# A change to a kernel

A Trainium2 kernel in raw Bass. Each change is traced through the code before it is run; then its result is given, and at the end why.

## The inputs

From the reference program:

~~~python
kernel_name = 'mk_perceiver_d1_seqx_r4_1ae3d5'
~~~

The reference program's inputs, by name, type and shape:

~~~text
x: float32 [2, 64, 256]
ctx_1024: float32 [2, 1024, 256]
L0_xattn_Wq: float32 [256, 1024]
L0_xattn_Wkv: float32 [256, 2048]
L0_xattn_null_key: float32 [64]
L0_xattn_null_value: float32 [64]
L0_xattn_Wout: float32 [1024, 256]
L0_xattn_bout: float32 [256]
L0_attn_Wq: float32 [256, 256]
L0_attn_Wk: float32 [256, 256]
L0_attn_Wv: float32 [256, 512]
L0_attn_Wg: float32 [256, 512]
L0_attn_Wgk1: float32 [256, 16]
L0_attn_Wgk2: float32 [16, 256]
L0_attn_bgk2: float32 [256]
L0_attn_Wo: float32 [512, 256]
L0_attn_g_norm_weight: float32 [128]
L0_ffn_wg: float32 [256, 8]
L0_ffn_fc1_w: float32 [8, 1024, 256]
L0_ffn_fc1_b: float32 [8, 1024]
L0_ffn_fc2_w: float32 [8, 1024, 256]
L0_ffn_fc2_b: float32 [8, 256]
L0_ffn_ln_gamma: float32 [256]
L0_ffn_ln_beta: float32 [256]
~~~

## The kernel

This version passes the check below. Parts that the changes do not touch are left out, as marked.

~~~python
from contextlib import ExitStack
import numpy as np
import concourse.bass as bass
from concourse import mybir
F32 = mybir.dt.float32
F32R = mybir.dt.float32r
BF16 = mybir.dt.bfloat16
F16 = mybir.dt.float16
U32 = mybir.dt.uint32
ALU = mybir.AluOpType
ACT = mybir.ActivationFunctionType
AX = mybir.AxisListType
P = 128
B, S, D = 2, 64, 256
NK = 1024
H, DH = 16, 64
INNER = H * DH
DC = D // P
CK = 256
NC = NK // CK
KT = CK // P
G = 2
HG = H // G
PG = HG // 2
NPAIR = H // 2
PK = PG // KT
LH, LDK, LDV, LR = 4, 64, 128, 16
UNIT = 1024.0
SCORE_SCALE = DH ** -0.5 / UNIT ** 2
LEVELS = [32, 16, 8, 4, 2, 1]
NL = len(LEVELS)
GATE_NORM = 16.0
E, FH = 8, 1024
FC = FH // P
N_TOK = B * S
CAP = 2 * int(1.25 * ((N_TOK + E - 1) // E))
SLOTS = 64
LN_EPS = 1e-5
GATE_EPS = 1.1920929e-07
assert B * S == P and CAP <= SLOTS
C_EYE, C_ONES, C_STRICT, C_IOTA8, C_FIRST, C_MASK, C_DECAY, C_SLOT = 0, 128, 256, 384, 392, 400, 784, 1552
C_WIDTH = C_SLOT + E * SLOTS
# ... lines 43 to 50 left out
    for n, half in enumerate(LEVELS):
        block, right = t // (2 * half), t // half % 2 == 1
# ... lines 53 to 56 left out
        u, at = t[:, None], t[None, :]
# ... lines 58 to 62 left out
def block_kernel(nc, a, out):
    with ExitStack() as whole:
        def sem(name):
            return whole.enter_context(nc.semaphore(name))
        def alloc(stack, name, shape, dt=F32):
            return stack.enter_context(nc.sbuf_tensor(name, shape, dt))
        ps = whole.enter_context(nc.psum_tensor("ps", [P, 8, 512], F32))
        def keep(name, shape, dt=F32):
            return alloc(whole, name, shape, dt)
        const = keep("const", [P, C_WIDTH])
        eye = const[:, C_EYE:C_EYE + P]
# ... lines 74 to 86 left out
        xnT = keep("xnT", [P, DC, P])
# ... lines 88 to 92 left out
        w_lq = keep("w_lq", [P, DC, LH * LDK])
        w_lk = keep("w_lk", [P, DC, LH * LDK])
        w_lv = keep("w_lv", [P, DC, LH * LDV])
        w_lg = keep("w_lg", [P, DC, LH * LDV])
# ... lines 97 to 113 left out
        NE = 4
# ... lines 115 to 138 left out
        lin = ExitStack()
        lqT = alloc(lin, "lqT", [P, 2, 2, P])
        lkT = alloc(lin, "lkT", [P, 2, P])
        lowT = alloc(lin, "lowT", [32, P])
        gate = alloc(lin, "gate", [P, 4, LH * LDK])
        lv = alloc(lin, "lv", [P, LH * LDV])
        silu = alloc(lin, "silu", [P, 2, LH * LDV])
        decay = alloc(lin, "decay", [P, 2, NL, P])
        kx = alloc(lin, "kx", [P, 2, NL, P])
        qx = alloc(lin, "qx", [P, 2, NL, 2, 64])
        att = alloc(lin, "att", [P, LH, P])
        lo = alloc(lin, "lo", [P, 3, LH * LDV])
        loT = decay[:, 0, 0:LH]
        lstat = alloc(lin, "lstat", [P, 4, LH])
        lin.close()
        moe = whole
        top = alloc(moe, "top", [P, E])
        top_idx = alloc(moe, "top_idx", [P, E], U32)
        below = alloc(moe, "below", [P, E])
# ... lines 158 to 240 left out
        qk_psum = sem("qk_psum")
        qk_ready = sem("qk_ready")
        v_psum = sem("v_psum")
        v_ready = sem("v_ready")
        g_psum = sem("g_psum")
        gln_ready = sem("gln_ready")
        g_ready = sem("g_ready")
        dec_psum = sem("dec_psum")
        dec_ready = sem("dec_ready")
        gtanh_ready = sem("gtanh_ready")
        kx_ready = sem("kx_ready")
        kx_pool = sem("kx_pool")
        gain_ready = sem("gain_ready")
        own_psum = sem("own_psum")
        qx_ready = sem("qx_ready")
        lev_psum = sem("lev_psum")
        att_ready = sem("att_ready")
# ... lines 258 to 290 left out
        NU = len(units)
        STEPS = NU * KT
        AHEAD = KT + 1
        def mix_bank(half, g):
            return 2 * half + g
        K_BANK, S_BANK = 4, 6
        NULL_BANK = (3, 0)
        Y_BANK = (2, 5)
        def den_bank(g):
            return (4, 6)[g]
        def value_bank(g):
            return (5, 7)[g]
        def w_k_piece(w, i):
            return w[:, i // KT, :, (i % KT) * PK * P:(i % KT + 1) * PK * P]
        block = whole.enter_context(nc.Block())
        @block.sync
        def _(sp):
            def load_ctxT(n):
                if n >= 2:
                    if n == 2:
                        sp.wait_ge(first_ready, 1)
                    else:
                        sp.wait_ge(ctxT_ready, n - 2)
                cols = slice(n * CK, (n + 1) * CK)
                sp.dma_start(stage_t[:, n % 2], a["ctxT"][:, cols].rearrange("(c p) n -> p c n", p=P)).then_inc(ld_ctxT[n], 16)
            def load_ctx(n):
                if n >= 2:
                    sp.wait_ge(ctx_ready, n - 1)
                rows = slice(n * CK, (n + 1) * CK)
                sp.dma_start(stage_n[:, n % 2], a["ctx"][rows].rearrange("(t p) d -> p t d", p=P)).then_inc(ld_ctx[n], 16)
            def load_wk(i):
                sp.dma_start(w_k_piece(w_k_stage, i),
                             a["Wkv"][:, i * PK * P:(i + 1) * PK * P].rearrange("(c p) n -> p c n", p=P)).then_inc(ld_wk[i], 16)
            def chunked(name, p=P):
                return a[name].rearrange("(c p) n -> p c n", p=p)
            def in_each_row(name):
                return a[name].rearrange("(o d) -> o d", o=1).broadcast_to([P, a[name].shape[0]])
# ... lines 328 to 348 left out
            def spread_queries(g):
                sp.wait_ge(q_low, g + 1)
                for r in range(2):
                    for half in range(2):
                        sp.dma_start(q_two[64 * half:64 * half + 64, g, r],
                                     q_split[64 * r:64 * r + 64, g]).then_inc(ld_q[g], 16)
# ... lines 355 to 366 left out
            sp.dma_start(w_lv[:], chunked("lWv")).then_inc(ld_lin, 16)
            sp.dma_start(w_lg[:], chunked("lWg")).then_inc(ld_lin, 16)
            sp.dma_start(w_lo[:], chunked("lWo")).then_inc(ld_lin, 16)
            sp.dma_start(w_gk1[:], chunked("Wgk1")).then_inc(ld_lin, 16)
# ... lines 371 to 392 left out
        def _(pool):
            nc.gpsimd.memset(warmer[:], 0.5).then_inc(warmer_ready, 1)
            nc.gpsimd.memset(minus_half[:], -0.5).then_inc(half_ready, 1)
            pool.wait_ge(half_ready, 1)
            def low_part(dst, full, high):
                return nc.gpsimd.tensor_tensor(dst, full, high.bitcast(F32), ALU.subtract)
            def low_wk(i):
                pool.wait_ge(wk_high, i + 1)
                low_part(w_k_piece(w_k_l, i), w_k_piece(w_k_stage, i), w_k_piece(w_k_h, i)).then_inc(wk_ready[i], 1)
            def low_ctxT(n):
                pool.wait_ge(ctxT_high, n)
                low_part(ctxT_l[:, n % 2], stage_t[:, n % 2], ctxT_h[:, n % 2]).then_inc(ctxT_ready, 1)
            def low_ctx(n):
                pool.wait_ge(ctx_high, n + 1)
                low_part(ctx_l[:, n % 2], stage_n[:, n % 2], ctx_h[:, n % 2]).then_inc(ctx_ready, 1)
            for n in range(3):
                pool.wait_ge(var_ready, n + 1)
                nc.gpsimd.tensor_tensor(stat[:, n, 9:10], stat[:, n, 8:9], minus_half[:, 0:1], ALU.pow).then_inc(rstd_ready, 1)
                if n == 0:
                    nc.gpsimd.memset(ex_sum[:], 0.0).then_inc(zero_ready, 1)
                    low_wk(2)
                    low_wk(3)
                    low_ctxT(1)
                    pool.wait_ge(zero_ready, 1)
                    pool.wait_ge(ctxT_ready, 1)
                    pool.wait_ge(null_ready, 2)
                    for r in range(2):
                        row = slice(64 * r, 64 * r + 1)
                        heads = ex_sum[row].rearrange("p (j r) b q -> p r j (b q)", r=2)[:, r]
                        nc.gpsimd.tensor_copy(heads, null_ex[row]).then_inc(null_sums, 1)
                    pool.wait_ge(null_sums, 2)
                    low_ctx(0)
                    for n in range(1, B * NC):
                        low_ctx(n)
                        if n + 1 < B * NC:
                            low_ctxT(n + 1)
                    pool.wait_ge(ld_null_v, 16)
                    nc.gpsimd.tensor_scalar(null_ex[:], null_ex[:], null_v[:], None, ALU.mult).then_inc(null_values, 1)
                    pool.wait_ge(ld_const, 16)
                    nc.gpsimd.tensor_copy(strict_b[:], strict).then_inc(triangle_ready, 1)
                    nc.gpsimd.tensor_copy(ones_b[:], ones).then_inc(triangle_ready, 1)
                    pool.wait_ge(wo_psum, 1)
                    nc.gpsimd.memset(lowT[:], 1.0).then_inc(zero_ready, 1)
                    nc.gpsimd.memset(lqT[:], 0.0).then_inc(zero_ready, 1)
                if n == 1:
                    pool.wait_ge(qk_ready, 3)
                    for pair, first, last in ((1, 0, 4), (0, 4, NL), (1, 4, NL)):
                        pool.wait_ge(dec_ready, 2 if first == 0 else 3)
                        nc.gpsimd.tensor_tensor(kx[:, pair, first:last], decay[:, pair, first:last],
                                                lkT[:, pair].unsqueeze(1).broadcast_to([P, last - first, P]),
                                                ALU.mult).then_inc(kx_pool, 1)
                    pool.wait_ge(ms_ready, 1)
                    nc.gpsimd.tensor_tensor(lstat[:, 2], lstat[:, 1], minus_half[:], ALU.pow).then_inc(lr_ready, 1)
                if n == 2:
                    nc.gpsimd.memset(hT[:], 0.0).then_inc(zero_ready, 1)
            pool.wait_ge(var_ready, 4)
            nc.gpsimd.tensor_tensor(stat[:, 3, 9:10], stat[:, 3, 8:9], minus_half[:, 0:1], ALU.pow).then_inc(rstd_ready, 1)
        @block.scalar
        def _(act):
            seq = [0]
            def link(ins):
                seq[0] += 1
                ins.then_inc(act_seq, 1)
                act.wait_ge(act_seq, seq[0])
            def copy(dst, src, done):
                nc.scalar.activation(dst, src, ACT.Copy).then_inc(done, 1)
            def split_wk(i):
                act.wait_ge(ld_wk[i], 16)
                copy(w_k_piece(w_k_h, i), w_k_piece(w_k_stage, i), wk_high)
            def keys_tanh(kp):
# ... lines 463 to 469 left out
                for r in range(2):
                    rows = slice(64 * r, 64 * r + 64)
                    nc.scalar.activation(keys[rows, u % 2, PK * i:PK * (i + 1), r],
                                         full[rows].rearrange("p (j n) -> p j n", j=PK), ACT.Copy,
                                         scale=UNIT).then_inc(k_high, 1)
            split_wk(0)
            act.wait_ge(ld_ctxT[0], 16)
# ... lines 477 to 481 left out
            for j in range(2):
                act.wait_ge(q_psum, j + 1)
                src = ps[:, 1 + j].rearrange("p (j t) -> p j t", t=P)
                nc.scalar.activation(qT[:, 4 * j:4 * j + 4], src, ACT.Tanh).then_inc(q_tanh, 1)
                split_wk(2 + j)
            keys_tanh(1)
            for j in range(2):
                act.wait_ge(null_psum, j + 1)
                nc.scalar.activation(null_ex[:, 4 * j:4 * j + 4], ps[:, NULL_BANK[j]].rearrange("p (j t) -> p j t", t=P),
                                     ACT.Exp, scale=DH ** -0.5).then_inc(null_ready, 1)
            keys_tanh(2)
            for s in range(STEPS):
# ... lines 494 to 498 left out
                nc.scalar.activation(ex_h[:, r], full, ACT.Exp, scale=SCORE_SCALE)
                nc.scalar.activation(full, full, ACT.Exp, scale=SCORE_SCALE).then_inc(e_ready, 1)
                if s + AHEAD < STEPS:
                    keys_tanh(s + AHEAD)
# ... lines 503 to 508 left out
            act.wait_ge(xnT_psum, 2)
            copy(xnT[:], ps[:, 0, 0:DC * P].rearrange("p (c t) -> p c t", c=DC), xnT_ready)
            act.wait_ge(logit_psum, 1)
            link(nc.scalar.activation(gate[:, 0], ps[:, 3, D:2 * D], ACT.Abs))
            link(nc.scalar.activation(gate[:, 1], gate[:, 0], ACT.Exp, scale=-1.0))
            nc.scalar.activation(gate[:, 2], gate[:, 1], ACT.Ln, bias=1.0).then_inc(gln_ready, 1)
            for pair in range(2):
                act.wait_ge(dec_psum, pair + 1)
                nc.scalar.activation(decay[:, pair, 0:4], ps[:, 6 + pair].rearrange("p (l t) -> p l t", t=P), ACT.Exp,
                                     scale=1.0 / GATE_NORM).then_inc(dec_ready, 1)
            act.wait_ge(dec_psum, 3)
            nc.scalar.activation(decay[:, :, 4:NL], ps[:, 2].rearrange("p (j l t) -> p j l t", j=2, t=P), ACT.Exp,
                                 scale=1.0 / GATE_NORM).then_inc(dec_ready, 1)
            act.preload_act_table_set("exp_and_others")
            act.wait_ge(v_psum, 1)
            copy(lv[:], ps[:, 4], v_ready)
            act.wait_ge(g_psum, 1)
            nc.scalar.activation(silu[:, 0], ps[:, 5], ACT.Tanh, scale=0.5).then_inc(gtanh_ready, 1)
            for h in range(LH):
                act.wait_ge(lo_psum, h // 2 + 1)
# ... lines 529 to 536 left out
            act.wait_ge(below_ready, 1)
            nc.scalar.activation(top_exp[:], below[:], ACT.Exp, accum_out=gate_sum[:, 0:1]).then_inc(top_exp_ready, 1)
            act.wait_ge(xd_psum, 1)
            copy(xd[:, :, 0:P], ps[:, 6, 0:DC * P].rearrange("p (c n) -> p c n", c=DC), xd_ready)
            for n in range(E // 2):
# ... lines 542 to 549 left out
                for half in range(2):
# ... lines 551 to 553 left out
                    nc.scalar.activation(ht[:, 4 * half:4 * half + 4], hu[:, 4 * half:4 * half + 4], ACT.Tanh,
                                         scale=0.5).then_inc(ht_ready, 1)
                if n == 0:
                    act.wait_ge(gatedT_psum, 1)
                    copy(gatedT[:], ps[:, 3].rearrange("p (n t) -> p n t", t=P), gatedT_ready)
        @block.vector
        def _(dve):
            V = nc.vector
            seq = [0]
            def link(ins):
                seq[0] += 1
                ins.then_inc(dve_seq, 1)
                dve.wait_ge(dve_seq, seq[0])
            def norm_stats(n, src):
                link(V.bn_stats(stat[:, n, 0:6], src))
                link(V.bn_aggr(stat[:, n, 6:8], stat[:, n, 0:6]))
                V.tensor_scalar(stat[:, n, 8:9], stat[:, n, 7:8], LN_EPS, None, ALU.add).then_inc(var_ready, 1)
            def normalise(n, dst, src):
                dve.wait_ge(rstd_ready, n + 1)
                return V.tensor_scalar(dst, src, stat[:, n, 6:7], stat[:, n, 9:10], ALU.subtract, ALU.mult)
            def low_part(dst, full, high):
                return V.tensor_tensor(dst, full, high.bitcast(F32), ALU.subtract)
            def split_wk(i):
                dve.wait_ge(wk_high, i + 1)
                low_part(w_k_piece(w_k_l, i), w_k_piece(w_k_stage, i), w_k_piece(w_k_h, i)).then_inc(wk_ready[i], 1)
            def high_ctxT(n):
                dve.wait_ge(ld_ctxT[n], 16)
                if n >= 2:
                    dve.wait_ge(k_psum, G * KT * (n - 1))
                V.tensor_copy(ctxT_h[:, n % 2], stage_t[:, n % 2]).then_inc(ctxT_high, 1)
            def high_ctx(n):
                dve.wait_ge(ld_ctx[n], 16)
                if n >= 2:
                    dve.wait_ge(mix_done, G * KT * (n - 1))
                V.tensor_copy(ctx_h[:, n % 2], stage_n[:, n % 2]).then_inc(ctx_high, 1)
            def split_queries(g):
                dve.wait_ge(q_tanh, g + 1)
                full = qT[:, PG * g:PG * (g + 1)]
                V.tensor_scalar(q_split[:, g, 0], full, UNIT, None, ALU.mult).then_inc(q_high, 1)
                dve.wait_ge(q_high, g + 1)
                V.scalar_tensor_tensor(out=q_split[:, g, 1], in0=full, scalar=UNIT, in1=q_split[:, g, 0], op0=ALU.mult,
                                       op1=ALU.subtract).then_inc(q_low, 1)
            def low_keys(kp):
                u, i = divmod(kp, KT)
                for r in range(2):
                    mine, other = slice(64 * r, 64 * r + 64), slice(64 - 64 * r, 128 - 64 * r)
                    dve.wait_ge(k_high, 2 * kp + r + 1)
                    V.scalar_tensor_tensor(out=keys[other, u % 2, PK * i:PK * (i + 1), r],
                                           in0=ps[mine, K_BANK + kp % 2].rearrange("p (j n) -> p j n", j=PK), scalar=UNIT,
                                           in1=keys[mine, u % 2, PK * i:PK * (i + 1), r], op0=ALU.mult,
                                           op1=ALU.subtract).then_inc(k_ready, 1)
            def evacuate(u):
                b, c, g = units[u]
                dve.wait_ge(mix_done, KT * (u + 1))
                for half in range(DC):
                    V.tensor_copy(mixT[:, half, HG * g:HG * (g + 1), b, :],
                                  ps[:, mix_bank(half, g)].rearrange("p (h q) -> p h q", q=S)).then_inc(mixT_ready, 1)
            def add_to_sum(s):
                b, c, g = units[s // KT]
                total = ex_sum[:, HG * g:HG * (g + 1), b, :]
                if s == 0:
                    dve.wait_ge(null_sums, 2)
                else:
                    dve.wait_ge(esum_ready, s)
                V.tensor_tensor(total, total, ps[:, S_BANK + s % 2].rearrange("p (h q) -> p h q", q=S),
                                ALU.add).then_inc(esum_ready, 1)
# ... lines 620 to 625 left out
            dve.wait_ge(xnT_psum, 1)
            V.tensor_copy(xnT[:], ps[:, 0, 0:DC * P].rearrange("p (c t) -> p c t", c=DC)).then_inc(xnT_ready, 1)
            split_wk(1)
            split_queries(0)
# ... lines 630 to 663 left out
            for g in range(G):
# ... lines 665 to 668 left out
                dve.wait_ge(share_ready, g + 1)
                V.tensor_tensor(mine, mine, share[:, g], ALU.mult).then_inc(o_ready, 1)
            dve.wait_ge(wo_psum, 1)
            norm_stats(1, ps[:, 2, 0:D])
            normalise(1, xn[:], ps[:, 2, 0:D]).then_inc(xn_ready, 1)
            V.tensor_copy(x1[:], ps[:, 2, 0:D]).then_inc(x1_ready, 1)
            dve.wait_ge(low_psum, 1)
            dve.wait_ge(zero_ready, 3)
            V.tensor_copy(lowT[0:LR], ps[0:LR, 3, 0:P]).then_inc(low_ready, 1)
            dve.wait_ge(qk_psum, 1)
            qk = ps[:, 1].rearrange("p (w j t) -> p w j t", w=2, j=2)
            def scaled_queries(r):
                rows = slice(64 * r, 64 * r + 64)
                V.tensor_scalar(lqT[rows, :, r, :], qk[rows, 0], LDK ** -0.5, None, ALU.mult).then_inc(qk_ready, 1)
            scaled_queries(0)
            dve.wait_ge(gln_ready, 1)
            V.scalar_tensor_tensor(out=gate[:, 3], in0=ps[:, 3, D:2 * D], scalar=0.0, in1=gate[:, 2], op0=ALU.min,
                                   op1=ALU.subtract).then_inc(g_ready, 1)
            scaled_queries(1)
            V.tensor_copy(lkT[:], qk[:, 1]).then_inc(qk_ready, 1)
            dve.wait_ge(qk_ready, 3)
            def decayed_queries(pair, levels):
                for n in levels:
                    half = LEVELS[n]
                    right = lqT[:, pair].rearrange("p r (m w l) -> p r m w l", w=2, l=half)[:, :, :, 1, :]
                    dec = decay[:, pair, n].rearrange("p (m w l) -> p m w l", w=2, l=half)[:, :, 1, :]
                    dec = dec.unsqueeze(1).broadcast_to([P, 2, 64 // half, half])
                    V.tensor_tensor(qx[:, pair, n].rearrange("p r (m l) -> p r m l", l=half), right, dec,
                                    ALU.mult).then_inc(qx_ready, 1)
            dve.wait_ge(dec_ready, 1)
            V.tensor_tensor(kx[:, 0, 0:4], decay[:, 0, 0:4], lkT[:, 0].unsqueeze(1).broadcast_to([P, 4, P]),
                            ALU.mult).then_inc(kx_ready, 1)
            decayed_queries(0, range(4))
            dve.wait_ge(dec_ready, 2)
            decayed_queries(1, range(4))
            dve.wait_ge(dec_ready, 3)
            for pair in range(2):
                decayed_queries(pair, range(4, NL))
            dve.wait_ge(own_psum, 1)
            for pair in range(2):
                V.tensor_tensor(att[:, 2 * pair:2 * pair + 2], ps[:, 0, 256 * pair:256 * pair + 256].rearrange("p (h t) -> p h t", t=P),
                                eye.unsqueeze(1).broadcast_to([P, 2, P]), ALU.mult).then_inc(att_ready, 1)
            for n, half in enumerate(LEVELS):
                dve.wait_ge(lev_psum, 1 + n // 2)
                for pair in range(2):
                    at = 256 * (n % 2) + 128 * pair
                    src = ps[:, (1, 6, 7)[n // 2], at:at + 128].rearrange("p (h m l) -> p h m l", h=2, l=half)
                    mask = const[:, C_MASK + 64 * n:C_MASK + 64 * n + 64].bitcast(U32).rearrange("p (m l) -> p m l", l=half)
                    mask = mask.unsqueeze(1).broadcast_to([P, 2, 64 // half, half])
                    dst = att[:, 2 * pair:2 * pair + 2].rearrange("p h (m w l) -> p h m w l", w=2, l=half)[:, :, :, 1, :]
                    dve.wait_ge(att_ready, 2 * n + pair + 1)
                    V.copy_predicated(dst, mask, src).then_inc(att_ready, 1)
            dve.wait_ge(gtanh_ready, 1)
            link(V.scalar_tensor_tensor(out=silu[:, 1], in0=silu[:, 0], scalar=1.0, in1=ps[:, 5], op0=ALU.add,
                                        op1=ALU.mult))
            V.tensor_tensor(lo[:, 1].rearrange("p (h d) -> p h d", d=LDV),
                            silu[:, 1].rearrange("p (h d) -> p h d", d=LDV),
                            gnorm[:].unsqueeze(1).broadcast_to([P, LH, LDV]), ALU.mult).then_inc(gain_ready, 1)
            dve.wait_ge(sq_ready, 4)
            V.tensor_scalar(lstat[:, 1], lstat[:, 0], 4.0 / LDV, 4.0 * LN_EPS, ALU.mult, ALU.add).then_inc(ms_ready, 1)
            dve.wait_ge(lr_ready, 1)
            dve.wait_ge(gain_ready, 1)
            for h in range(LH):
                V.scalar_tensor_tensor(out=lo[:, 2, h * LDV:(h + 1) * LDV],
                                       in0=ps[:, 2 + h // 2, (h % 2) * LDV:(h % 2 + 1) * LDV],
                                       scalar=lstat[:, 2, h:h + 1], in1=lo[:, 1, h * LDV:(h + 1) * LDV],
                                       op0=ALU.mult, op1=ALU.mult).then_inc(lo_ready, 1)
            dve.wait_ge(lw_psum, 1)
            norm_stats(2, ps[:, 4, 0:D])
# ... lines 738 to 746 left out
            V.tensor_tensor(pick[:], iota8.unsqueeze(1).broadcast_to([P, 2, E]),
                            top_idx[:, 0:2].unsqueeze(2).broadcast_to([P, 2, E]), ALU.is_equal).then_inc(pick_ready, 1)
            V.tensor_scalar(below[:], top[:], top[:, 0:1], None, ALU.subtract).then_inc(below_ready, 1)
            dve.wait_ge(loc_psum, 1)
            places = ps[:, 2, 0:2 * E].rearrange("p (k e) -> p k e", k=2)
# ... lines 752 to 759 left out
            def one_hot(cols):
                link(V.tensor_scalar(onehot[:, cols], slot_no[:, cols], slot[:, 0:1], None, ALU.is_equal))
                V.scalar_tensor_tensor(out=onehot[:, cols], in0=slot_no[:, cols], scalar=slot[:, 1:2],
                                       in1=onehot[:, cols].bitcast(F32), op0=ALU.is_equal, op1=ALU.add).then_inc(oh_ready, 1)
# ... lines 764 to 773 left out
            def gated_one_hot():
                for k in range(2):
                    ins = V.tensor_scalar(gated[:, k], slot_no, slot[:, k:k + 1], gates[:, k:k + 1], ALU.is_equal,
                                          ALU.mult)
                link(ins)
                V.tensor_tensor(gated[:, 0], gated[:, 0], gated[:, 1], ALU.add).then_inc(gated_ready, 1)
            dve.wait_ge(zero_ready, 4)
            def bias_and_silu(n):
                for half in range(2):
# ... lines 783 to 787 left out
                    V.tensor_tensor(hu[:, chunks],
                                    ps[:, 6 + half].rearrange("p (c e s) -> p c e s", c=4, e=2)[:, :, :, 0:CAP],
                                    bias.broadcast_to([P, 4, 2, CAP]), ALU.add).then_inc(hu_ready, 1)
                for half in range(2):
                    chunks = slice(4 * half, 4 * half + 4)
# ... lines 793 to 797 left out
            def rows_out(n):
                dve.wait_ge(y_psum, n + 1)
                if n >= 2:
                    dve.wait_ge(c_psum, n - 1)
                V.scalar_tensor_tensor(out=ysb[:, n % 2], in0=ps[:, Y_BANK[n % 2], 0:D], scalar=0.5, in1=b2[:, n],
                                       op0=ALU.mult, op1=ALU.add).then_inc(y_ready, 1)
# ... lines 804 to 821 left out
        def _(pe):
            MM = nc.tensor.matmul
            def warm(n, bank):
                for _ in range(n):
                    MM(ps[:, bank], warmer[:, 0:P], warmer[:], start=True, stop=True)
            def transpose_xn(n):
                pe.wait_ge(xn_ready, n + 1)
                for c in range(DC):
                    last = nc.tensor.transpose(ps[:, 0, c * P:(c + 1) * P], xn[:, c * P:(c + 1) * P], eye)
                last.then_inc(xnT_psum, 1)
            def split_product(dst, lhs, rhs, start, stop):
                parts = [(0, 0), (0, 1), (1, 0)]
                for m, (i, j) in enumerate(parts):
                    last = MM(dst, lhs[i], rhs[j], start=start and m == 0, stop=stop and m == len(parts) - 1)
                return last
# ... lines 837 to 884 left out
            def denominators(g):
                pe.wait_ge(esum_ready, STEPS - (G - 1 - g) * KT)
                for j in range(PG):
                    for r in range(2):
                        h = HG * g + 2 * j + r
                        last = MM(ps[64 * r:64 * r + 64, den_bank(g), j * P:(j + 1) * P], ones[:, 0:DH],
                                  ex_sum[:, h].rearrange("p b q -> p (b q)"), start=True, stop=True)
                last.then_inc(den_psum, 1)
            def values(g):
                pe.wait_ge(mixT_ready, G * DC)
                pe.wait_ge(mixT_last, DC * (g + 1))
                pe.wait_ge(ld_wv, 32)
                for j in range(PG):
                    for half in range(DC):
                        for r in range(2):
                            h = HG * g + 2 * j + r
                            last = MM(ps[64 * r:64 * r + 64, value_bank(g), j * P:(j + 1) * P],
                                      w_v[:, half, h * DH:(h + 1) * DH],
                                      mixT[:, half, h].rearrange("p b q -> p (b q)"), start=half == 0,
                                      stop=half == DC - 1)
                last.then_inc(o_psum, 1)
            def output(g):
                if g == 0:
                    pe.wait_ge(x0_ready, 1)
                    pe.wait_ge(mixT_last, DC)
                    MM(ps[:, 2, 0:D], eye, x0[:], start=True, stop=False)
                pe.wait_ge(o_ready, g + 1)
                for n in range(4 * g, 4 * g + 4):
                    last = MM(ps[:, 2, 0:D], mixedT[:, n], w_out[:, n], start=False, stop=n == FC - 1)
                if g == G - 1:
                    last.then_inc(wo_psum, 1)
# ... lines 916 to 933 left out
            for j in range(2):
                MM(ps[:, NULL_BANK[j]], null_kt[:], qT[:, 4 * j:4 * j + 4].rearrange("p j t -> p (j t)"), start=True,
                   stop=True).then_inc(null_psum, 1)
            project_keys(2)
            LAG = 2
# ... lines 939 to 951 left out
            denominators(1)
            weighted_sum(STEPS - 1)
            values(0)
            values(1)
            output(0)
            output(1)
            warm(4, 7)
            transpose_xn(1)
            pe.wait_ge(xnT_ready, 2)
            pe.wait_ge(ld_lin, 16 * 8)
            pe.wait_ge(ld_const, 16)
            for c in range(DC):
                last = MM(ps[0:LR, 3, 0:P], w_gk1[:, c], xnT[:, c], start=c == 0, stop=c == DC - 1)
            last.then_inc(low_psum, 1)
            def queries_or_keys(w, weight):
                for j in range(2):
                    for c in range(DC):
                        last = MM(ps[:, 1, (2 * w + j) * P:(2 * w + j + 1) * P], weight[:, c, j * P:(j + 1) * P],
                                  xnT[:, c], start=c == 0, stop=c == DC - 1)
                return last
            queries_or_keys(0, w_lq)
            pe.wait_ge(low_ready, 1)
            MM(ps[:, 3, D:2 * D], lowT[0:LR + 1], w_gk2[0:LR + 1], start=True, stop=True).then_inc(logit_psum, 1)
            queries_or_keys(1, w_lk).then_inc(qk_psum, 1)
            MM(ps[:, 4], xnT[:, 0], w_lv[:, 0], start=True, stop=False)
            MM(ps[:, 5], xnT[:, 0], w_lg[:, 0], start=True, stop=False)
            pe.wait_ge(g_ready, 1)
            for pair in range(2):
                MM(ps[:, 6 + pair], gate[:, 3, pair * P:(pair + 1) * P], const[:, C_DECAY:C_DECAY + 4 * P], start=True,
                   stop=True).then_inc(dec_psum, 1)
            for pair in range(2):
                last = MM(ps[:, 2, 2 * pair * P:2 * (pair + 1) * P], gate[:, 3, pair * P:(pair + 1) * P],
                          const[:, C_DECAY + 4 * P:C_DECAY + NL * P], start=True, stop=True)
            last.then_inc(dec_psum, 1)
            pe.wait_ge(qk_ready, 3)
            for pair in range(2):
                last = MM(ps[:, 0, 2 * pair * P:2 * (pair + 1) * P], lkT[:, pair], lqT[:, pair], start=True, stop=True)
            last.then_inc(own_psum, 1)
            MM(ps[:, 4], xnT[:, 1], w_lv[:, 1], start=False, stop=True).then_inc(v_psum, 1)
            pe.wait_ge(dec_ready, 2)
            for n in range(NL):
                for pair in range(2):
                    if n < 4:
                        if pair == 0:
                            pe.wait_ge(kx_ready, 1)
                        else:
                            pe.wait_ge(kx_pool, 1)
                        pe.wait_ge(qx_ready, 4 * pair + n + 1)
                    else:
                        pe.wait_ge(kx_pool, 2 + pair)
                        pe.wait_ge(qx_ready, 8 + 2 * pair + n - 4 + 1)
                    at = 256 * (n % 2) + 128 * pair
                    last = MM(ps[:, (1, 6, 7)[n // 2], at:at + 128], kx[:, pair, n], qx[:, pair, n], start=True,
                              stop=True)
                if n % 2:
                    last.then_inc(lev_psum, 1)
            MM(ps[:, 5], xnT[:, 1], w_lg[:, 1], start=False, stop=True).then_inc(g_psum, 1)
            pe.wait_ge(v_ready, 1)
            for h in range(LH):
                pe.wait_ge(att_ready, 2 * NL + 1 + h // 2)
                last = MM(ps[:, 2 + h // 2, (h % 2) * LDV:(h % 2 + 1) * LDV], att[:, h], lv[:, h * LDV:(h + 1) * LDV],
                          start=True, stop=True)
                if h % 2:
                    last.then_inc(lo_psum, 1)
            pe.wait_ge(x1_ready, 1)
            MM(ps[:, 4, 0:D], eye, x1[:], start=True, stop=False)
# ... lines 1018 to 1039 left out
            MM(ps[:, 2, 0:2 * E], strict_b[:], pick[:].rearrange("p k e -> p (k e)"), start=True, stop=False,
               skip_group_check=True)
            MM(ps[:, 2, E:2 * E], ones_b[:], pick[:, 0], start=False, stop=True, skip_group_check=True).then_inc(loc_psum, 1)
            warm(6, 7)
            def dispatch(dst, c, cols):
                MM(dst, xn_h[:, c * P:(c + 1) * P], onehot[:, cols], start=True, stop=False)
                return MM(dst, xn_l[:, c * P:(c + 1) * P], onehot[:, cols], start=False, stop=True)
# ... lines 1047 to 1053 left out
            def up(n):
                for j in range(2):
                    pe.wait_ge(ld_exp[2 * n + j], 32)
                for half in range(2):
                    if n:
                        pe.wait_ge(hid_ready, 2 * (n - 1) + half + 1)
                    for c in range(DC):
                        for j in range(2):
                            e = 2 * n + j
                            last = MM(ps[SLOTS * j:SLOTS * (j + 1), half], xd[:, c, e * SLOTS:(e + 1) * SLOTS],
                                      w1[e][:, c, half * 512:(half + 1) * 512], start=c == 0, stop=c == DC - 1)
                    last.then_inc(f1_psum, 1)
            def turn(n):
                for half in range(2):
                    pe.wait_ge(hid_ready, 2 * n + half + 1)
                    if n:
                        pe.wait_ge(hu_ready, 2 * (n - 1) + half + 1)
                    for c in range(4):
                        last = nc.tensor.transpose(ps[:, 6 + half, c * P:(c + 1) * P],
                                                   hid[:, (4 * half + c) * P:(4 * half + c + 1) * P], eye)
                    last.then_inc(hidT_psum, 1)
            def down(n):
                pe.wait_ge(hT_ready, 2 * n + 2)
                if n >= 2:
                    pe.wait_ge(y_ready, n - 1)
                for c in range(FC):
                    for j in range(2):
                        last = MM(ps[SLOTS * j:SLOTS * (j + 1), Y_BANK[n % 2], 0:D], hT[:, n % 2, c, j], w2[2 * n + j][:, c],
                                  start=c == 0, stop=c == FC - 1)
                last.then_inc(y_psum, 1)
            def combine(n):
                pe.wait_ge(y_ready, n + 1)
                if n == 0:
                    pe.wait_ge(gatedT_ready, 1)
                MM(ps[:, 4, 0:D], gatedT[:, n], ysb[:, n % 2], start=False, stop=n == E // 2 - 1).then_inc(c_psum, 1)
# ... lines 1089 to 1112 left out
_PLAIN = {
# ... lines 1114 to 1118 left out
def kernel(**inputs):
# ... lines 1120 to 1132 left out
    arrays["null_k"], arrays["null_v"] = null_k, np.tile(v["L0_xattn_null_value"], 2)[:, None]
# ... lines 1134 to 1136 left out
    for name, x in arrays.items():
        feed[f"in_{name}"] = x = np.ascontiguousarray(x)
        a[name] = nc.dram_tensor(f"in_{name}", x.shape, mybir.dt.from_np(x.dtype), kind="ExternalInput").ap()
    out = nc.dram_tensor("out_x", (P, D), F32, kind="ExternalOutput").ap()
# ... lines 1141 to 1144 left out
~~~

## The check

Each version is built for the chip and then run in the instruction-level simulator with its race detector on. The run must end, and the outputs must be finite and agree with the reference within bounds. A version can fail by a data race, a semaphore race, a deadlock, NaN or inf, wrong values, a read of memory that it has not written, or a refusal by the build. The simulator fills memory that was never written with NaN and refuses most reads of bytes that still belong to an earlier tile.

## Change 1, to the kernel above

~~~diff
--- before.py
+++ after.py
@@ -143,12 +143,13 @@
         gate = alloc(lin, "gate", [P, 4, LH * LDK])
         lv = alloc(lin, "lv", [P, LH * LDV])
         silu = alloc(lin, "silu", [P, 2, LH * LDV])
-        decay = alloc(lin, "decay", [P, 2, NL, P])
+        decay_p1 = alloc(lin, "decay_p1", [P, 4, P])
+        decay_rest = alloc(lin, "decay_rest", [P, 2, NL - 4, P])
         kx = alloc(lin, "kx", [P, 2, NL, P])
-        qx = alloc(lin, "qx", [P, 2, NL, 2, 64])
+        qx = alloc(lin, "qx", [P, 2, NL, 2, P])
         att = alloc(lin, "att", [P, LH, P])
-        lo = alloc(lin, "lo", [P, 3, LH * LDV])
-        loT = decay[:, 0, 0:LH]
+        lo = qx[:].rearrange("p j n r t -> p (j n r t)").rearrange("p (k d) -> p k d", d=LH * LDV)
+        loT = decay_p1
         lstat = alloc(lin, "lstat", [P, 4, LH])
         lin.close()
         moe = whole
@@ -247,6 +248,8 @@
         g_ready = sem("g_ready")
         dec_psum = sem("dec_psum")
         dec_ready = sem("dec_ready")
+        dec_copy = sem("dec_copy")
+        lk_ready = sem("lk_ready")
         gtanh_ready = sem("gtanh_ready")
         kx_ready = sem("kx_ready")
         kx_pool = sem("kx_pool")
@@ -435,10 +438,11 @@
                     nc.gpsimd.memset(lowT[:], 1.0).then_inc(zero_ready, 1)
                     nc.gpsimd.memset(lqT[:], 0.0).then_inc(zero_ready, 1)
                 if n == 1:
-                    pool.wait_ge(qk_ready, 3)
+                    pool.wait_ge(lk_ready, 1)
                     for pair, first, last in ((1, 0, 4), (0, 4, NL), (1, 4, NL)):
-                        pool.wait_ge(dec_ready, 2 if first == 0 else 3)
-                        nc.gpsimd.tensor_tensor(kx[:, pair, first:last], decay[:, pair, first:last],
+                        pool.wait_ge(dec_copy, 1 if first == 0 else 2)
+                        dec = decay_p1[:] if first == 0 else decay_rest[:, pair]
+                        nc.gpsimd.tensor_tensor(kx[:, pair, first:last], dec,
                                                 lkT[:, pair].unsqueeze(1).broadcast_to([P, last - first, P]),
                                                 ALU.mult).then_inc(kx_pool, 1)
                     pool.wait_ge(ms_ready, 1)
@@ -512,13 +516,18 @@
             link(nc.scalar.activation(gate[:, 0], ps[:, 3, D:2 * D], ACT.Abs))
             link(nc.scalar.activation(gate[:, 1], gate[:, 0], ACT.Exp, scale=-1.0))
             nc.scalar.activation(gate[:, 2], gate[:, 1], ACT.Ln, bias=1.0).then_inc(gln_ready, 1)
-            for pair in range(2):
-                act.wait_ge(dec_psum, pair + 1)
-                nc.scalar.activation(decay[:, pair, 0:4], ps[:, 6 + pair].rearrange("p (l t) -> p l t", t=P), ACT.Exp,
-                                     scale=1.0 / GATE_NORM).then_inc(dec_ready, 1)
+            act.wait_ge(qk_psum, 1)
+            copy(lkT[:], ps[:, 5, 0:2 * P].rearrange("p (j t) -> p j t", j=2), lk_ready)
+            def decay_exp(dst, bank, done):
+                nc.scalar.activation(dst, ps[:, bank], ACT.Exp, scale=1.0 / GATE_NORM).then_inc(done, 1)
+            act.wait_ge(dec_psum, 1)
+            decay_exp(ps[:, 6], 6, dec_ready)
+            act.wait_ge(dec_psum, 2)
+            decay_exp(decay_p1[:].rearrange("p l t -> p (l t)"), 7, dec_copy)
+            decay_exp(ps[:, 7], 7, dec_ready)
             act.wait_ge(dec_psum, 3)
-            nc.scalar.activation(decay[:, :, 4:NL], ps[:, 2].rearrange("p (j l t) -> p j l t", j=2, t=P), ACT.Exp,
-                                 scale=1.0 / GATE_NORM).then_inc(dec_ready, 1)
+            decay_exp(decay_rest[:].rearrange("p j l t -> p (j l t)"), 2, dec_copy)
+            decay_exp(ps[:, 2], 2, dec_ready)
             act.preload_act_table_set("exp_and_others")
             act.wait_ge(v_psum, 1)
             copy(lv[:], ps[:, 4], v_ready)
@@ -675,49 +684,45 @@
             dve.wait_ge(low_psum, 1)
             dve.wait_ge(zero_ready, 3)
             V.tensor_copy(lowT[0:LR], ps[0:LR, 3, 0:P]).then_inc(low_ready, 1)
-            dve.wait_ge(qk_psum, 1)
-            qk = ps[:, 1].rearrange("p (w j t) -> p w j t", w=2, j=2)
+            queries = ps[:, 1, 0:2 * P].rearrange("p (j t) -> p j t", j=2)
             def scaled_queries(r):
                 rows = slice(64 * r, 64 * r + 64)
-                V.tensor_scalar(lqT[rows, :, r, :], qk[rows, 0], LDK ** -0.5, None, ALU.mult).then_inc(qk_ready, 1)
-            scaled_queries(0)
+                V.tensor_scalar(lqT[rows, :, r, :], queries[rows], LDK ** -0.5, None, ALU.mult).then_inc(qk_ready, 1)
             dve.wait_ge(gln_ready, 1)
             V.scalar_tensor_tensor(out=gate[:, 3], in0=ps[:, 3, D:2 * D], scalar=0.0, in1=gate[:, 2], op0=ALU.min,
                                    op1=ALU.subtract).then_inc(g_ready, 1)
+            dve.wait_ge(qk_psum, 1)
+            scaled_queries(0)
             scaled_queries(1)
-            V.tensor_copy(lkT[:], qk[:, 1]).then_inc(qk_ready, 1)
-            dve.wait_ge(qk_ready, 3)
-            def decayed_queries(pair, levels):
-                for n in levels:
-                    half = LEVELS[n]
-                    right = lqT[:, pair].rearrange("p r (m w l) -> p r m w l", w=2, l=half)[:, :, :, 1, :]
-                    dec = decay[:, pair, n].rearrange("p (m w l) -> p m w l", w=2, l=half)[:, :, 1, :]
-                    dec = dec.unsqueeze(1).broadcast_to([P, 2, 64 // half, half])
-                    V.tensor_tensor(qx[:, pair, n].rearrange("p r (m l) -> p r m l", l=half), right, dec,
-                                    ALU.mult).then_inc(qx_ready, 1)
+            dve.wait_ge(qk_ready, 2)
+            dve.wait_ge(lk_ready, 1)
+            def decayed_queries(pair, first, dec):
+                count = dec.shape[1]
+                V.tensor_tensor(qx[:, pair, first:first + count], dec.unsqueeze(2).broadcast_to([P, count, 2, P]),
+                                lqT[:, pair].unsqueeze(1).broadcast_to([P, count, 2, P]), ALU.mult).then_inc(qx_ready, 1)
+            def in_bank(bank):
+                return ps[:, bank].rearrange("p (l t) -> p l t", t=P)
             dve.wait_ge(dec_ready, 1)
-            V.tensor_tensor(kx[:, 0, 0:4], decay[:, 0, 0:4], lkT[:, 0].unsqueeze(1).broadcast_to([P, 4, P]),
+            V.tensor_tensor(kx[:, 0, 0:4], in_bank(6), lkT[:, 0].unsqueeze(1).broadcast_to([P, 4, P]),
                             ALU.mult).then_inc(kx_ready, 1)
-            decayed_queries(0, range(4))
+            decayed_queries(0, 0, in_bank(6))
             dve.wait_ge(dec_ready, 2)
-            decayed_queries(1, range(4))
+            decayed_queries(1, 0, in_bank(7))
             dve.wait_ge(dec_ready, 3)
-            for pair in range(2):
-                decayed_queries(pair, range(4, NL))
+            decayed_queries(0, 4, in_bank(2)[:, 0:2])
+            decayed_queries(1, 4, in_bank(2)[:, 2:4])
             dve.wait_ge(own_psum, 1)
-            for pair in range(2):
-                V.tensor_tensor(att[:, 2 * pair:2 * pair + 2], ps[:, 0, 256 * pair:256 * pair + 256].rearrange("p (h t) -> p h t", t=P),
-                                eye.unsqueeze(1).broadcast_to([P, 2, P]), ALU.mult).then_inc(att_ready, 1)
+            V.tensor_tensor(att[:], ps[:, 0].rearrange("p (h t) -> p h t", t=P), eye.unsqueeze(1).broadcast_to([P, LH, P]),
+                            ALU.mult).then_inc(att_ready, 1)
             for n, half in enumerate(LEVELS):
                 dve.wait_ge(lev_psum, 1 + n // 2)
-                for pair in range(2):
-                    at = 256 * (n % 2) + 128 * pair
-                    src = ps[:, (1, 6, 7)[n // 2], at:at + 128].rearrange("p (h m l) -> p h m l", h=2, l=half)
-                    mask = const[:, C_MASK + 64 * n:C_MASK + 64 * n + 64].bitcast(U32).rearrange("p (m l) -> p m l", l=half)
-                    mask = mask.unsqueeze(1).broadcast_to([P, 2, 64 // half, half])
-                    dst = att[:, 2 * pair:2 * pair + 2].rearrange("p h (m w l) -> p h m w l", w=2, l=half)[:, :, :, 1, :]
-                    dve.wait_ge(att_ready, 2 * n + pair + 1)
-                    V.copy_predicated(dst, mask, src).then_inc(att_ready, 1)
+                at = 256 * (n % 2)
+                src = ps[:, (1, 6, 7)[n // 2], at:at + 256].rearrange("p (h m l) -> p h m l", h=LH, l=half)
+                mask = const[:, C_MASK + 64 * n:C_MASK + 64 * n + 64].bitcast(U32).rearrange("p (m l) -> p m l", l=half)
+                mask = mask.unsqueeze(1).broadcast_to([P, LH, 64 // half, half])
+                dst = att[:].rearrange("p h (m w l) -> p h m w l", w=2, l=half)[:, :, :, 1, :]
+                dve.wait_ge(att_ready, n + 1)
+                V.copy_predicated(dst, mask, src).then_inc(att_ready, 1)
             dve.wait_ge(gtanh_ready, 1)
             link(V.scalar_tensor_tensor(out=silu[:, 1], in0=silu[:, 0], scalar=1.0, in1=ps[:, 5], op0=ALU.add,
                                         op1=ALU.mult))
@@ -955,26 +960,26 @@
             values(1)
             output(0)
             output(1)
-            warm(4, 7)
+            warm(10, 7)
             transpose_xn(1)
+            warm(2, 7)
             pe.wait_ge(xnT_ready, 2)
             pe.wait_ge(ld_lin, 16 * 8)
             pe.wait_ge(ld_const, 16)
             for c in range(DC):
                 last = MM(ps[0:LR, 3, 0:P], w_gk1[:, c], xnT[:, c], start=c == 0, stop=c == DC - 1)
             last.then_inc(low_psum, 1)
-            def queries_or_keys(w, weight):
-                for j in range(2):
-                    for c in range(DC):
-                        last = MM(ps[:, 1, (2 * w + j) * P:(2 * w + j + 1) * P], weight[:, c, j * P:(j + 1) * P],
-                                  xnT[:, c], start=c == 0, stop=c == DC - 1)
+            def query_or_key(w, weight, j):
+                for c in range(DC):
+                    last = MM(ps[:, (1, 5)[w], j * P:(j + 1) * P], weight[:, c, j * P:(j + 1) * P],
+                              xnT[:, c], start=c == 0, stop=c == DC - 1)
                 return last
-            queries_or_keys(0, w_lq)
+            query_or_key(0, w_lq, 0)
             pe.wait_ge(low_ready, 1)
             MM(ps[:, 3, D:2 * D], lowT[0:LR + 1], w_gk2[0:LR + 1], start=True, stop=True).then_inc(logit_psum, 1)
-            queries_or_keys(1, w_lk).then_inc(qk_psum, 1)
-            MM(ps[:, 4], xnT[:, 0], w_lv[:, 0], start=True, stop=False)
-            MM(ps[:, 5], xnT[:, 0], w_lg[:, 0], start=True, stop=False)
+            query_or_key(0, w_lq, 1)
+            query_or_key(1, w_lk, 0)
+            query_or_key(1, w_lk, 1).then_inc(qk_psum, 1)
             pe.wait_ge(g_ready, 1)
             for pair in range(2):
                 MM(ps[:, 6 + pair], gate[:, 3, pair * P:(pair + 1) * P], const[:, C_DECAY:C_DECAY + 4 * P], start=True,
@@ -983,32 +988,38 @@
                 last = MM(ps[:, 2, 2 * pair * P:2 * (pair + 1) * P], gate[:, 3, pair * P:(pair + 1) * P],
                           const[:, C_DECAY + 4 * P:C_DECAY + NL * P], start=True, stop=True)
             last.then_inc(dec_psum, 1)
-            pe.wait_ge(qk_ready, 3)
+            pe.wait_ge(qk_ready, 2)
+            pe.wait_ge(lk_ready, 1)
             for pair in range(2):
                 last = MM(ps[:, 0, 2 * pair * P:2 * (pair + 1) * P], lkT[:, pair], lqT[:, pair], start=True, stop=True)
             last.then_inc(own_psum, 1)
+            def level(pair, n):
+                half, at = LEVELS[n], 256 * (n % 2) + 128 * pair
+                right = qx[:, pair, n].rearrange("p r (m w l) -> p r m w l", w=2, l=half)[:, :, :, 1, :]
+                return MM(ps[:, (1, 6, 7)[n // 2], at:at + 128], kx[:, pair, n], right, start=True, stop=True)
+            pe.wait_ge(kx_ready, 1)
+            pe.wait_ge(qx_ready, 1)
+            for n in range(4):
+                level(0, n)
+            MM(ps[:, 4], xnT[:, 0], w_lv[:, 0], start=True, stop=False)
             MM(ps[:, 4], xnT[:, 1], w_lv[:, 1], start=False, stop=True).then_inc(v_psum, 1)
-            pe.wait_ge(dec_ready, 2)
-            for n in range(NL):
-                for pair in range(2):
-                    if n < 4:
-                        if pair == 0:
-                            pe.wait_ge(kx_ready, 1)
-                        else:
-                            pe.wait_ge(kx_pool, 1)
-                        pe.wait_ge(qx_ready, 4 * pair + n + 1)
-                    else:
-                        pe.wait_ge(kx_pool, 2 + pair)
-                        pe.wait_ge(qx_ready, 8 + 2 * pair + n - 4 + 1)
-                    at = 256 * (n % 2) + 128 * pair
-                    last = MM(ps[:, (1, 6, 7)[n // 2], at:at + 128], kx[:, pair, n], qx[:, pair, n], start=True,
-                              stop=True)
+            pe.wait_ge(kx_pool, 1)
+            pe.wait_ge(qx_ready, 2)
+            for n in range(4):
+                last = level(1, n)
                 if n % 2:
                     last.then_inc(lev_psum, 1)
+            MM(ps[:, 5], xnT[:, 0], w_lg[:, 0], start=True, stop=False)
+            for pair in range(2):
+                pe.wait_ge(kx_pool, 2 + pair)
+                pe.wait_ge(qx_ready, 3 + pair)
+                for n in range(4, NL):
+                    last = level(pair, n)
+            last.then_inc(lev_psum, 1)
             MM(ps[:, 5], xnT[:, 1], w_lg[:, 1], start=False, stop=True).then_inc(g_psum, 1)
             pe.wait_ge(v_ready, 1)
             for h in range(LH):
-                pe.wait_ge(att_ready, 2 * NL + 1 + h // 2)
+                pe.wait_ge(att_ready, NL + 1)
                 last = MM(ps[:, 2 + h // 2, (h % 2) * LDV:(h % 2 + 1) * LDV], att[:, h], lv[:, h * LDV:(h + 1) * LDV],
                           start=True, stop=True)
                 if h % 2:
~~~

### Trace

1. The hunks, in order.
- H1: `decay` becomes `decay_p1` [P,4,128] and `decay_rest` [P,2,2,128]; `qx` doubles to last dim 128; `lo` aliases `qx`; `loT` is `decay_p1`.
- H2: semaphores `dec_copy`, `lk_ready`.
- H3 (pool): `kx` products follow `lk_ready`, `dec_copy`.
- H4 (act): copies bank 5 into `lkT`; Exp in place in banks 6, 7, 2, plus SBUF copies from banks 7, 2.
- H5 (dve): queries from bank 1; `qx` in four ops read from banks 6, 7, 2; `att` ops merged, `att_ready` 14 to 7.
- H6 (pe): more `warm` into bank 7; keys to bank 5; `w_lv`/`w_lg` matmuls moved.
- H7 (pe): `level()` reordered; `pe.wait_ge(dec_ready, 2)` removed; `att_ready` target `NL + 1`.

2. Space, bytes per partition in `lin`. `decay` was 2·6·128·4 = 6144; now 2048 + 2048 = 4096. `qx` goes 6144 to 12288. `lo` (3·512·4 = 6144) is no longer allocated. Net −2048 + 6144 − 6144 = −2048: the stack shrinks. The `lo` view is 3072 elements, so [P,6,512], and indices 0..2 exist. Later offsets move; what `moe` lays over them is in lines left out.

3. Semaphore totals. `qk_ready`: two `scaled_queries`, waits at 2. `lk_ready` 1. `dec_ready` 3, `dec_copy` 2, `qx_ready` 4 (pe waits 1, 2, 3, 4), `kx_pool` 3, `lev_psum` 2 + 1 = 3, `att_ready` 1 + 6 = 7 = `NL + 1`. Each semaphore has one producing engine, and every target is reached. A cycle? Act's `qk_psum` needs pe past `low_ready` only; dve's `g_ready` needs `gln_ready`, which act gives before that wait. Nothing loops back.

4. The in-place Exp after an SBUF copy from the same bank. Act issues
`decay_exp(decay_p1[:].rearrange(...), 7, dec_copy)` then `decay_exp(ps[:, 7], 7, dec_ready)` with no wait between, and the same pair on bank 2. The first reads `ps[:, 7]` columns 0..511, the second overwrites them. Is the write ordered after the earlier read has finished? The Trainium skill, page "PSUM — Partial Sum Buffer", calls the ScalarE queue strict FIFO; it does not say that this orders a read's completion before the next write, and ACTIVATEs overlap back to back. The unchanged lines `activation(ex_h[:, r], full, ACT.Exp, ...)` then `activation(full, full, ACT.Exp, ...)` have this same shape on act, which lowers the suspicion without closing it. Both stream columns ascending, reader ahead of writer, so the values hold. A detector report stays possible.

5. Bank 6. Pe writes it (`dec_psum` 1); act waits 1, Exp in place, `dec_ready` 1; dve waits 1 and reads it twice (`kx_ready` 1, `qx_ready` 1). Pe waits both before `level(0, 2)` and `level(0, 3)` overwrite columns 0..127 and 256..383. `level(1, 2..3)` fill 128..255 and 384..511, the last giving `lev_psum` 2, which dve needs for n = 2, 3. The removed `dec_ready` 2 is covered here by `qx_ready` 1, which follows `dec_ready` 1.

6. Bank 7. `warm` writes precede the decay matmul on pe, and matmuls complete in order. Act reads after `dec_psum` 2. Dve reads after `dec_ready` 2, the increment of act's last access to the bank. Pe overwrites in `level(0, 4)` after `kx_pool` 2 and `qx_ready` 3; `qx_ready` 2 was dve's read of bank 7, and `kx_pool` ≥ 1 implies `dec_copy` 1. All act and dve accesses are done by then.

7. Bank 2. The decay matmul overwrites the bank dve read for `x1`; it follows `g_ready`, unchanged. Columns are pair·256 + l·128, so `in_bank(2)[:, 0:2]` is pair 0 levels 4, 5 and `[:, 2:4]` pair 1, matching `decay_rest` "(j l t)". Dve reads after `dec_ready` 3. The `lo` matmuls into bank 2 follow `qx_ready` 4 and `att_ready` 7 on pe, so the reads are over.

8. Bank 1. Both query groups finish before `qk_psum`; dve reads after it. `level(0, 0)` overwrites after `qk_ready` 2. Dve's n = 0, 1 reads need `lev_psum` 1, given at `level(1, 1)`, the last write to bank 1. While dve reads bank 1, pe writes 6, 5, 7; while it reads 6, pe writes 5, 7. No bank is shared.

9. Bank 5. Keys now land there first. The earlier user is `value_bank(0)`, read by dve in lines left out before `o_ready`; pe waited `o_ready` in `output`. Act copies after `qk_psum`; `MM(ps[:, 5], xnT[:, 0], w_lg[:, 0], start=True ...)` comes after `pe.wait_ge(lk_ready, 1)`. Between its two halves only bank 7 gets `start=True`, so the written-bits of bank 5 survive. Bank 4's two halves are adjacent.

10. `lkT` and `lqT`. Act now writes `lkT`; pool, dve and pe each wait `lk_ready` 1 before reading. `lin` bytes are reused after `wo_psum`, which precedes `qk_psum`. Is pool's `memset(lqT)` (`zero_ready` 3) ahead of `scaled_queries`? `dve.wait_ge(zero_ready, 3)` stands earlier. Dve's own read follows `qk_ready` 2. Pool no longer waits `qk_ready` and does not read `lqT`.

11. `qx` values. `qx[:, pair, n, r, t] = dec[n, t]·lqT[pair, r, t]` for all 128 t; `level` selects `w = 1`, 2·64 = 128 columns, as before. Output order r, m, l at `at + 128·pair` gives h = 2·pair + r across 256 columns, matching `h=LH`. For n = 5: half 1, m 64, bank 7, at 256. One PSUM input per dve op; access patterns have three free dims; the strided moving operand is [r, m, l]. All 12288 bytes are written under `qx`.

12. The alias `lo` in `qx`. `lo[:, 1]` is elements 512..1023 (pair 0, levels 2, 3), `lo[:, 2]` 1024..1535 (levels 4, 5), `lo[:, 0]` levels 0, 1. Dve writes `lo[:, 1]` after `lev_psum` 3 and `gtanh_ready`, which follows `g_psum`, after every `level` read. Act's writes follow `lo_psum`; their body is left out. `loT` over `decay_p1`: pool's read ends at `kx_pool` 1, seen by pe; the writer is left out but depends on `lo_ready`. Same shape [P,4,128] as before.

13. `att`. The first write waits `own_psum`; each `copy_predicated` waits `att_ready` n + 1, chaining 1..7. Bank 0 is rewritten after `xnT_ready` 2 as before.

14. Weighing. No fault certain on every schedule turned up. The riskiest new accesses are the in-place Exp right behind a read of banks 7 and 2 (step 4), not closed by a semaphore but safe in value, and pe's overwrite of bank 7, closed by `pe.wait_ge(qx_ready, 3 + pair)`. The forecast is a pass, with a reported race on the act pairs as the likeliest alternative.

Verdict before the run: it passes the check (chance of passing: 69 in 100).

### Result

The version passed the check. It also gave the right result on a Trainium2 chip.

## Why change 1 passed

A near version failed with a data race:

~~~text
PsumBankConflict: PSUM bank conflict (core 0): Activation READ(ps) and the earlier DVE READ(ps) both use PSUM bank 1, partitions 0-31, and nothing orders them: the earlier instruction is DVE instruction #174 and engine Activation is only synchronized with DVE instructions through #172.
Prior Instruction I-1041 : DVE TensorScalarPtr wait:S[qk_psum]>=1 out=[dt.float32@lqT_set:[[512, 64], [256, 2], [1, 128]]] in=[dt.float32@ps_set+512:[[4096, 64], [1, 256]], 0.125] op0=AluOpType.mult reverse0=False op1=AluOpType.bypass reverse1=False apply_transpose=False is_tensor_scalar_addr=False is_scalar_tensor_tensor=False is_tensor_tensor_scan=False negate_second_output=False  update:S[qk_ready]++1
[cut]
~~~

From that version to this one:

~~~diff
--- before.py
+++ after.py
@@ -518,5 +518,5 @@
             nc.scalar.activation(gate[:, 2], gate[:, 1], ACT.Ln, bias=1.0).then_inc(gln_ready, 1)
             act.wait_ge(qk_psum, 1)
-            copy(lkT[:], ps[:, 1].rearrange("p (w j t) -> p w j t", w=2, j=2)[:, 1], lk_ready)
+            copy(lkT[:], ps[:, 5, 0:2 * P].rearrange("p (j t) -> p j t", j=2), lk_ready)
             def decay_exp(dst, bank, done):
                 nc.scalar.activation(dst, ps[:, bank], ACT.Exp, scale=1.0 / GATE_NORM).then_inc(done, 1)
@@ -685,8 +685,8 @@
             dve.wait_ge(zero_ready, 3)
             V.tensor_copy(lowT[0:LR], ps[0:LR, 3, 0:P]).then_inc(low_ready, 1)
-            qk = ps[:, 1].rearrange("p (w j t) -> p w j t", w=2, j=2)
+            queries = ps[:, 1, 0:2 * P].rearrange("p (j t) -> p j t", j=2)
             def scaled_queries(r):
                 rows = slice(64 * r, 64 * r + 64)
-                V.tensor_scalar(lqT[rows, :, r, :], qk[rows, 0], LDK ** -0.5, None, ALU.mult).then_inc(qk_ready, 1)
+                V.tensor_scalar(lqT[rows, :, r, :], queries[rows], LDK ** -0.5, None, ALU.mult).then_inc(qk_ready, 1)
             dve.wait_ge(gln_ready, 1)
             V.scalar_tensor_tensor(out=gate[:, 3], in0=ps[:, 3, D:2 * D], scalar=0.0, in1=gate[:, 2], op0=ALU.min,
@@ -972,5 +972,5 @@
             def query_or_key(w, weight, j):
                 for c in range(DC):
-                    last = MM(ps[:, 1, (2 * w + j) * P:(2 * w + j + 1) * P], weight[:, c, j * P:(j + 1) * P],
+                    last = MM(ps[:, (1, 5)[w], j * P:(j + 1) * P], weight[:, c, j * P:(j + 1) * P],
                               xnT[:, c], start=c == 0, stop=c == DC - 1)
                 return last
~~~

The tightest place is just after `qk_psum` reaches 1. That increment releases both act's `copy(lkT[:], ...)` and dve's `scaled_queries`, and no semaphore orders the two. What keeps them apart is the destination `ps[:, (1, 5)[w], j * P:(j + 1) * P]`: queries go to bank 1 and keys to bank 5. Act reads `ps[:, 5, 0:2 * P]`, and dve next touches bank 5 only after `gtanh_ready`.

The rule comes from the Trainium skill, page "PSUM — Partial Sum Buffer": two engines must not access one bank and quadrant at once, even two readers on disjoint columns. The chip raises a collision error and readers mostly get wrong data. The message applies the same rule.

In the near version the keys sat in columns 256..511 of bank 1. I-1041 is `scaled_queries(0)`: it writes `lqT`, reads `ps_set+512` (bank 1, 64 partitions, 256 columns), scales by 0.125 and waits on `qk_psum>=1`. The Activation instruction is cut from the message, but the `lkT` copy is the only act line that differs between the two versions, and in the near version it read `ps[:, 1]` right after `act.wait_ge(qk_psum, 1)`. Act was synchronized with DVE only through #172, and the read is #174. That version on a chip: not run.

The original kernel also kept keys in bank 1, but dve alone read both parts, through `V.tensor_copy(lkT[:], qk[:, 1])`.

The trace in hindsight. Steps 8 and 9 carried the outcome by placing queries in bank 1 and keys in bank 5. Step 8's "No bank is shared" compared dve only with pe; neither step noted that `qk_psum` releases act and dve together, which is why the split matters.

The detector did not report step 4's act pairs on banks 7 and 2, and the chip gave the right result. That their values hold on every run remains argued, not shown.

Left-out lines were guessed in step 9 (dve's read of `value_bank(0)` before `o_ready`) and step 12 (the `loT` writer depending on `lo_ready`).

To carry over. When a PSUM evacuation moves from VectorE to ScalarE in raw Bass, list every engine released by the same semaphore and check that no two touch one bank and quadrant unordered; two reads of different columns still collide.
